# A change to a kernel

A Trainium2 kernel in raw Bass. Each change is traced through the code before it is run; then its result is given, and at the end why.

## The inputs

From the reference program:

~~~python
kernel_name = 'mk_adaln_attn_ffn_d1_seqx_r4_5e171e'
~~~

The reference program's inputs, by name, type and shape:

~~~text
x: float32 [64, 64, 512]
itok_B_1_198: int32 [64]
itok_Bx257_0_4111: int32 [64, 257]
itok_B_37_3939: int32 [64]
L0_cond_weights: float32 [200, 64, 64]
L0_attn_A_log: float32 [512, 16]
L0_attn_D: float32 [512]
L0_attn_x_proj_w: float32 [160, 512]
L0_attn_dt_proj_w: float32 [512, 128]
L0_attn_dt_proj_b: float32 [512]
L0_cond2_Wq: float32 [512, 512]
L0_cond2_Wk: float32 [256, 512]
L0_cond2_Wv: float32 [256, 512]
L0_cond2_Wo: float32 [512, 512]
L0_cond2_q_norm_scale: float32 [64]
L0_cond2_k_norm_scale: float32 [64]
L0_cond2_k_blocks: float32 [4112, 4, 16, 64]
L0_cond2_v_blocks: float32 [4112, 4, 16, 64]
L0_ffn_w_r: float32 [512]
L0_ffn_b_r: float32 []
L0_ffn_w1: float32 [512, 2048]
L0_ffn_b1: float32 [2048]
L0_ffn_w2: float32 [2048, 512]
L0_ffn_b2: float32 [512]
~~~

## The kernel

This version passes the check below. Parts that the changes do not touch are left out, as marked.

~~~python
from contextlib import ExitStack
import numpy as np
import concourse.bass as bass
from concourse import mybir
F32 = mybir.dt.float32
I32 = mybir.dt.int32
ALU = mybir.AluOpType
ACT = mybir.ActivationFunctionType
AX = mybir.AxisListType
P = 128
B, T, D = 64, 64, 512
NTOK = B * T
NCH = D // P
NST = 16
TILE = 512
NT = NTOK // TILE
GRP = 128
NG = NTOK // GRP
H, G, HD = 8, 4, 64
HALF = HD // 2
BLOCK, WINDOW, NBLK = 16, 256, 257
NROW = B // 4 * NBLK * BLOCK
QW = H * HD + H
KV = 2 * G * HD
SCALE = 256.0 ** -0.5
EPS = 1e-6
SUB = 256
RING = 5
NSLOT = 21
# ... lines 30 to 33 left out
NKEY = NSLOT * BLOCK
# ... lines 35 to 40 left out
NWC = NWS // 2
# ... lines 42 to 44 left out
DF = 4 * D
# ... lines 46 to 56 left out
def constants(sheet):
    out, at = [], 0
# ... lines 59 to 65 left out
def early_tiles(early):
    dist, q_0, rope_0 = (early[0][:, a:z] for a, z in ((0, NKEY), (NKEY, NKEY + QW), (NKEY + QW, NKEY + QW + HD)))
    q_scale, q_1, rope_1 = (early[1][:, a:z] for a, z in
                            ((0, 2 * HD), (2 * HD, 2 * HD + QW), (2 * HD + QW, 3 * HD + QW)))
    return (q_scale.rearrange("p (a d) -> p a d", a=2), dist, [q_0, q_1],
            [x.rearrange("p (a f) -> p a f", a=2) for x in (rope_0, rope_1)])
def scan_block(nc, A, S, W, out):
    with ExitStack() as ctx:
        def sb(name, shape, dt=F32):
            return ctx.enter_context(nc.sbuf_tensor(name, shape, dt))
        def sem(name):
            return ctx.enter_context(nc.semaphore(name))
        psum = ctx.enter_context(nc.psum_tensor("scan_psum", [P, 8, 512], F32))
        decay = [psum[:, 2 * i:2 * i + 2, :].rearrange("p b t -> p (b t)") for i in range(2)]
# ... lines 80 to 86 stand in the diff
        neg_a = sb("neg_a", [P, NCH * NST])
        sheet = sb("sheet", [P, NSHEET])
        tau0, tok0, off_in, win_at, own_at, dt_bias, skip_d, a_log, inv, k_scale = constants(sheet)
        w_x = sb("w_x", [P, NCH, 160])
        w_dt = sb("w_dt", [P, D])
        w_qkv = sb("w_qkv", [P, NCH, 1024])
        at = 2 * NCH * TILE
        bc = [kv_at[:, at:at + 2 * NST * SUB].rearrange("p (n k t) -> p n k t", n=NST, k=2),
# ... lines 95 to 98 left out
        x1 = [early[1][:].rearrange("p (c t) -> p c t", c=NCH), sb("x1_1", [P, NCH, SUB])]
        hid = sb("hid", [P, RING, 4, SUB])
        x1_rows = sb("x1_rows", [P, 2, D])
        f_wo, f_w1 = sb("f_wo", [P, NCH, P]), sb("f_w1", [P, NCH, SUB])
# ... lines 103 to 108 left out
        sp_a = [sb(f"sp_a{i}", [P, NCH, GRP]) for i in range(2)]
        qg = [sb(f"qg{i}", [P, QW]) for i in range(2)]
        kvg = [sb(f"kvg{i}", [P, KV]) for i in range(2)]
# ... lines 112 to 117 left out
        k_rs = sb("k_rs", [P, G])
# ... lines 119 to 121 left out
        one_ks = sb("one_ks", [P, 2, HD])
        ints, numbers = sb("ints", [P, NINT], I32), sb("numbers", [P, NINT])
        part, cond_f, len_f, lens_f = (numbers[:, a:z] for a, z in ((0, 1), (1, 1 + NG), (1 + NG, 1 + 2 * NG), (1 + 2 * NG, NINT)))
        lens_i = ints[:, 1 + 2 * NG:NINT]
        pos_f = sb("pos_f", [P, NG])
        w_idx = sb("w_idx", [P, NG], I32)
# ... lines 128 to 142 stand in the diff
        def lay(buf, at, *shape):
            n = int(np.prod(shape))
            view = buf[:, at:at + n]
            if len(shape) == 3:
                view = view.rearrange("p (a b c) -> p a b c", b=shape[1], c=shape[2])
            elif len(shape) == 2:
# ... lines 149 to 185 left out
        st_q = [sem(f"st_q{i}") for i in range(2)]
        st_kv = [sem(f"st_kv{i}") for i in range(2)]
        st_rope = sem("st_rope")
        pe_u, pe_x, pe_z, pe_res = sem("pe_u"), sem("pe_x"), sem("pe_z"), sem("pe_res")
        pe_hc, pe_kv, pe_q = sem("pe_hc"), sem("pe_kv"), sem("pe_q")
        act_u, act_dr, act_sp = sem("act_u"), sem("act_dr"), sem("act_sp")
        act_exp, act_y, act_kv, act_q = sem("act_exp"), sem("act_y"), sem("act_kv"), sem("act_q")
        dve_du, dve_dbu, dve_h = sem("dve_du"), sem("dve_dbu"), sem("dve_h")
# ... lines 194 to 198 left out
        pe_turn, act_x1 = sem("pe_turn"), sem("act_x1")
        ld_wo, ld_fw, pe_fold, act_fold = sem("ld_wo"), sem("ld_fw"), sem("pe_fold"), sem("act_fold")
        st_w, st_r = sem("st_w"), sem("st_r")
        pe_last, act_lc, act_lr = sem("pe_last"), sem("act_lc"), sem("act_lr")
        dve_ls, dve_lk = sem("dve_ls"), sem("dve_lk")
        C_AT = 11
        C_FOUND = C_AT + 3 + 2
        C_BEATS = C_FOUND + NWC
# ... lines 207 to 218 stand in the diff
            return 1 <= n <= NROUTE
        block = ctx.enter_context(nc.Block(no_gpsimd_drain=True))
        class Parts:
            def __init__(self, t, q):
# ... lines 223 to 225 left out
                self.scan = within(0, 4 * NT - 1)
                self.next_scan = within(-1, 4 * NT - 2)
                self.after_scan = within(1, 4 * NT)
# ... lines 229 to 244 left out
        def _(sp):
# ... lines 246 to 292 left out
            def quarter(t, h, q, parts):
# ... lines 294 to 315 left out
                    store_rows(s - 1, 0)
                    store_rows(s - 1, 1)
# ... lines 318 to 324 stand in the diff
                    if s < 4 * NT:
                        wait(sp, pool_k, 5 * (g + 1))
                        sp.dma_start(S["kv_new"][bass.ds(g * GRP, GRP), :], kvg[p][:]).then_inc(st_kv[p], 16)
                if isinstance(t, int) and t == 0 and q == 2:
                    sp.wait_ge(c_a, 5)
                    sp.dma_start(S["cos"], cos[:]).then_inc(st_rope, 16)
                    sp.dma_start(S["sin"], sin[:]).then_inc(st_rope, 16)
                if isinstance(t, int) and t == NT and q < 2:
# ... lines 333 to 346 stand in the diff
                if k == 0:
                    sp.wait_ge(pe_res, NCH * (2 * NT - 1))
                    sp.dma_start(dist, A["dist"]).then_inc(a_const, 16)
                else:
                    sp.wait_ge(pe_q, NG - 2)
                    sp.wait_ge(pe_kv, NG - 2)
                    for i in range(2):
                        sp.dma_start(q_scale[:, i, :], A["q_scale2"][i].partition_broadcast(P)).then_inc(a_const, 16)
                sp.wait_ge(st_q[k], 16)
                sp.dma_start(q_in[k], S["q"][k * GRP:k * GRP + GRP, :]).then_inc(ld_q[k], 16)
                sp.dma_start(rope[k][:, 0, :], S["cos"][:, k * HALF:k * HALF + HALF]).then_inc(ld_q[k], 16)
                sp.dma_start(rope[k][:, 1, :], S["sin"][:, k * HALF:k * HALF + HALF]).then_inc(ld_q[k], 16)
            for dst, src, landed in ((ints, A["ints"], s_ints), (sheet, A["sheet"], s_sheet),
# ... lines 360 to 362 left out
                sp.dma_start(dst[:], src).then_inc(landed, 16)
# ... lines 364 to 495 left out
                    pool.indirect_dma_start(kv_tile(kv_at, b)[:, c, :], None, S["kv_new"],
                                            bass.IndirectOffsetOnAxis(ap=idx_new[:, c, b:b + 1], axis=0),
                                            bounds_check=NTOK - 1, oob_is_err=False).then_inc(ld_kv[b], 16)
# ... lines 499 to 522 left out
        def _(act):
# ... lines 524 to 527 left out
            def weight_blocks(g):
# ... lines 529 to 531 left out
                for b in range(2):
                    rows = slice(64 * b, 64 * b + 64)
                    nc.scalar.copy(w_pair[p][rows, HD * b:HD * b + HD], w_rows[p][rows, :]).then_inc(wpair_ok, 1)
            def take_u(g):
                i, at = place(g)
# ... lines 537 to 547 left out
            def add_bias(g):
                i, at = place(g)
# ... lines 550 to 565 left out
            def first_softplus(hf):
                done, at = (act_sph, act_sp)[hf], slice(2 * hf, 2 * hf + 2)
# ... lines 568 to 583 left out
            def quarter(t, h, q, parts):
                s = 4 * t + q
                def exps(k):
# ... lines 587 to 595 left out
                    wait(act, dve_h, e - 1)
                    at = SUB * (q // 2)
# ... lines 598 to 604 left out
                def sums(t, q, last):
                    c, b = 2 * (q % 2) + last, q // 2
                    act.wait_ge(pe_hc, 8 * (4 * t + q) + 4 * last + 4)
                    if 4 * t + q > 1:
                        act.wait_ge(st_x1[last], 16 * (4 * t + q))
                    nc.scalar.copy(x1_rows[:, :, P * c:P * c + P],
                                   y[c % 2][:, 0:SUB].rearrange("p (g d) -> p g d", g=2)).then_inc(act_y, 1)
                def take_x1(t, q, last):
                    c, b = 2 * (q % 2) + last, q // 2
                    act.wait_ge(pe_turn, 2 * (4 * t + q) + last + 1)
                    if c == 0:
                        wait(act, pe_kv, 4 * t + 2 * b - 2)
# ... lines 617 to 622 stand in the diff
                    act.wait_ge(pe_fold, folds(n))
                    wait(act, st_r, 16 * (n - 1))
                    nc.scalar.copy(r_out[0:1, :], y[1][0:1, SUB:SUB + P]).then_inc(act_fold, 1)
                def take_q():
                    g, p = s - 2, q % 2
                    act.wait_ge(pe_q, g + 1)
                    wait(act, st_q[p], 16 * (g // 2))
                    wait(act, act_ss, 12 * (g - 1))
                    nc.scalar.copy(qg[p][:, 0:D], pro).then_inc(act_q, 1)
                def take_kv():
                    g, p = s - 3, (q + 1) % 2
                    act.wait_ge(pe_kv, g + 1)
                    wait(act, st_kv[p], 16 * (g // 2))
# ... lines 636 to 638 left out
                    nc.scalar.copy(k_raw[:].rearrange("p g d -> p (g d)"), pro[:, 0:G * HD]).then_inc(act_kv, 1)
                def query_squares(g, p, heads):
                    act.wait_ge(act_q, g + 1)
                    wait(act, act_rs, 3 * g)
                    for i in heads:
                        nc.scalar.activation(sq[:, G + i, :], qg[p][:, HD * i:HD * i + HD], ACT.Square,
                                             accum_out=n_ss[:, G + i:G + i + 1]).then_inc(act_ss, 1)
# ... lines 646 to 650 left out
                def key_rms():
                    g = s - 3
                    act.wait_ge(act_ss, 12 * (g + 1) if s < 4 * NT else 12 * g + H)
# ... lines 654 to 659 left out
                    nc.scalar.activation(n_r0[:], n_ln[:], ACT.Exp, scale=-0.5).then_inc(act_rs, 1)
                if isinstance(t, int) and t == NT:
# ... lines 662 to 676 stand in the diff
                        exps(k)
                    if s == 0 and k == 1:
# ... lines 679 to 738 left out
                        cosines(k == 6)
                    if k == (4 if s == 4 * NT - 1 else 7) and parts.third:
# ... lines 741 to 766 stand in the diff
                act.wait_ge(act_lr, 3 * n + 1)
                nc.scalar.activation(last_ln[n][:, 0:w], last_mh[n][:, 0:w], ACT.Ln, scale=-2.0).then_inc(act_lr, 1)
                act.wait_ge(act_lr, 3 * n + 2)
                nc.scalar.activation(last_r0[n][:, 0:w], last_ln[n][:, 0:w], ACT.Exp, scale=-0.5).then_inc(act_lr, 1)
# ... lines 771 to 789 left out
        def _(dve):
            done = [0]
            def link(ins):
                done[0] += 1
                ins.then_inc(c_dve, 1)
                dve.wait_ge(c_dve, done[0])
# ... lines 796 to 879 left out
            def times_b(t, h, q, k):
# ... lines 881 to 887 left out
                wait(dve, pe_hc, e + 1 - RING)
                nc.vector.tensor_tensor(hid[:, e % RING, :, :], du[:, c % 2, :].unsqueeze(1).to_broadcast([P, 4, SUB]),
                                        bc[q // 2][:, 4 * j:4 * j + 4, 0, :], ALU.mult).then_inc(dve_dbu, 1)
            def prepare(t, h, q):
                if t == q == 0:
                    dve.wait_ge(pool_dh, 2)
                elif q % 2 == 0:
                    dve.wait_ge(pool_dl, 4 * t + q + 2)
                elif t == 0 and q == 1:
                    dve.wait_ge(pool_dl, 2)
                wait(dve, dve_dbu, 8 * (4 * t + q))
# ... lines 899 to 938 stand in the diff
                for k in range(8):
                    if k == 7 and parts.next_scan:
                        prepare(*after)
                    if k < 7 and parts.scan:
                        times_b(t, h, q, k + 1)
                    if parts.scan:
# ... lines 945 to 948 left out
                        nc.vector.tensor_tensor_scan(states, decay[k % 2], states, 0.0, ALU.mult, ALU.add
                                                     ).then_inc(dve_h, 1)
# ... lines 951 to 972 left out
        def _(pe):
# ... lines 974 to 992 left out
            def take_last():
                pe.wait_ge(c_idx, C_PLACED)
                pe.wait_ge(act_z, 2)
                for n in range(SC * NWC):
                    j, c = n // NWC, n % NWC
                    mm = nc.tensor.matmul(y[1][0:KC, 0:NKC * B], placed[:, c, j, :],
                                          match[:, c, :].rearrange("p (c j b) -> p j c b", c=NKC, j=SC)[:, j, :, :],
                                          start=(n == 0), stop=(n == SC * NWC - 1))
                mm.then_inc(c_pe, 1)
# ... lines 1002 to 1014 left out
            def project_x(g):
# ... lines 1016 to 1018 left out
                at = GRP * (g % 4)
# ... lines 1020 to 1032 left out
            def quarter(t, h, q, parts):
                s = 4 * t + q
                def project_qkv(j, i):
                    g, b = s - 2, (q // 2 + 1) % 2
                    if j == 0 and i == 0:
                        pe.wait_ge(act_x1, NCH * (2 * t + q // 2))
                        pe.wait_ge(act_z, min(s + 5, NG))
# ... lines 1040 to 1044 left out
                    at = GRP * (q % 2)
                    mm = nc.tensor.matmul(pro, x1[b][:, j, at:at + GRP], w_qkv[:, j, D * i:D * i + D],
                                          start=(j == 0), stop=(j == NCH - 1))
                    if j == NCH - 1:
                        mm.then_inc((pe_q, pe_kv)[i], 1)
                def turn_x1(t, q, last):
                    c, n = 2 * (q % 2) + last, 2 * (4 * t + q) + last
                    pe.wait_ge(act_y, n + 1)
# ... lines 1053 to 1077 stand in the diff
                        pe.wait_ge(ld_fw, 16 * (s // NCH + 1))
                    mm = nc.tensor.matmul(y[0][:, SUB:2 * SUB], f_wo[:, k, :], f_w1[:, k, :], start=False,
                                          stop=(k == NCH - 1), skip_group_check=True)
                    if k == NCH - 1:
                        mm.then_inc(pe_fold, 1)
                def route():
                    pe.wait_ge(ld_wo, 16 * (s + 1))
                    for k in range(NCH):
                        mm = nc.tensor.matmul(y[1][:, SUB:SUB + P], w_r[:, k:k + 1].to_broadcast([P, P]), f_wo[:, k, :],
# ... lines 1087 to 1097 stand in the diff
                        turn_x1(*((t, q - 1) if q else (t - 1, 3)), 1)
                    if k == 5 and parts.scan:
# ... lines 1100 to 1105 stand in the diff
                            if slot == 2 + 13 * n:
                                project_u(g)
                            if slot == 6 + 13 * n:
# ... lines 1109 to 1116 stand in the diff
                                if at[i_kv] <= slot < at[i_kv] + NCH:
                                    project_qkv(slot - at[i_kv], i_kv)
                        if parts.scan:
                            yc = [y[c % 2][:, P * g:P * g + P] for g in range(2)]
                            if i == 0:
                                if k % 4 == 0:
                                    n = NCH * (2 * t + b) + c
                                    wait(pe, act_x1, n - 1)
# ... lines 1125 to 1133 left out
                                    for g in range(2):
                                        at = SUB * b + P * g
# ... lines 1136 to 1157 left out
def attention_ffn_block(nc, A, S, W, out):
    LAST = NG - 1
    NTL = NG // 4
    NH = NF // 2
    with ExitStack() as ctx:
        def sb(name, shape, dt=F32):
            return ctx.enter_context(nc.sbuf_tensor(name, shape, dt))
        def sem(name):
            return ctx.enter_context(nc.semaphore(name))
        psum = ctx.enter_context(nc.psum_tensor("attn_psum", [P, 8, 512], F32))
# ... lines 1168 to 1178 left out
        before = sb("before", [P, P])
        slot_no = sb("slot_no", [P, 1])
        at = 3 * HD + QW
# ... lines 1182 to 1186 left out
        at = NKEY + QW + HD
# ... lines 1188 to 1195 left out
        total = [sb(f"total{i}", [P, 1]) for i in range(4)]
# ... lines 1197 to 1202 left out
        r_idx = [sb(f"r_idx{i}", [P, 1], I32) for i in range(4)]
        r_own, r_gt, r_eq, r_rank = (sb(n, [P, 1]) for n in ("r_own", "r_gt", "r_eq", "r_rank"))
        keep_t = [sb(f"keep_t{i}", [P, P]) for i in range(2)]
        x_rows = [sb(f"x_rows{i}", [P, D]) for i in range(2)]
        w1, w2 = W["w1"], W["w2"]
        at = 3 * HD + QW + 2 * P
        b1, b1_half = W["early"][1][:, at:at + NF], W["early"][1][:, at + NF:at + 2 * NF]
        b2 = sb("b2", [P, D])
# ... lines 1211 to 1221 left out
        ld_xg = [sem(f"ld_xg{i}") for i in range(2)]
        pe_kq, pe_sc, pe_pt, pe_pv = sem("pe_kq"), sem("pe_sc"), sem("pe_pt"), sem("pe_pv")
        pe_a, pe_row, pe_rank, pe_xt = sem("pe_a"), sem("pe_row"), sem("pe_rank"), sem("pe_xt")
        act_kq = sem("act_kq")
        act_far, act_e, act_pt = sem("act_far"), sem("act_e"), sem("act_pt")
        act_o, act_a, act_xt = sem("act_o"), sem("act_a"), sem("act_xt")
# ... lines 1228 to 1234 stand in the diff
        dve_in, dve_hid, dve_y = sem("dve_in"), sem("dve_hid"), sem("dve_y")
        NC, NLATE = 3, 9
        block = ctx.enter_context(nc.Block())
        class Parts:
            def __init__(self, m):
                self.own = m is None or m <= LAST
                self.nxt = m is None or m < LAST
                self.load = m is None or m + 2 <= LAST
                self.prev = m is None or 1 <= m <= LAST + 1
                self.prev2 = m is None or 2 <= m <= LAST + 2
# ... lines 1245 to 1255 left out
        def p_bank(m, u):
            at = 6 if first_pairs(m) and u % 2 else 3
            return psum[0:KC, at, 0:NKC * P]
        def last_tile(t):
            return isinstance(t, int) and t == NTL - 1
        def h_bank(t, s):
            return psum[:, 1 if last_tile(t) and s % 2 else 6, :]
        def y_bank(t, tt):
            return psum[:, 2 if last_tile(t) and tt else 7, :]
# ... lines 1265 to 1300 left out
        def _(pool):
# ... lines 1302 to 1319 left out
            def gather_rows(t, tt):
                wait(pool, dve_keep, 2 * (4 * t + 2 * tt + 2))
                for h in range(2):
                    wait(pool, st_a[h], 16 * (2 * t + tt + 1))
                wait(pool, pe_xt, 2 * t + tt - 1)
                pool.indirect_dma_start(x_rows[tt][:], None, S["a"][0:2 * P * (2 * t + tt + 1), :],
                                        bass.IndirectOffsetOnAxis(ap=r_idx[(2 * t + tt) % 4][:, 0:1], axis=0)
                                        ).then_inc(ld_xg[tt], 16)
            def add_rows(t, tt):
                n = 2 * t + tt
# ... lines 1330 to 1335 stand in the diff
                        gather_rows(i - 1, 0)
                    if i == 1 and s == 7:
# ... lines 1338 to 1341 left out
                    if i > 2 and s in (1, 3):
                        add_rows(i - 3, s // 2)
# ... lines 1344 to 1351 left out
            add_rows(NTL - 3, 0)
            gather_rows(NTL - 2, 1)
            add_rows(NTL - 3, 1)
            gather_rows(NTL - 1, 0)
# ... lines 1356 to 1363 stand in the diff
            def take_q(m, h):
                act.wait_ge(pe_kq, 5 * m + 2)
                wait(act, pe_sc, 8 * (m - 1))
                for gp in range(2):
                    mv = nc.scalar.copy(
# ... lines 1369 to 1371 left out
            def take_k(m, b, gp):
                act.wait_ge(pe_kq, kq_use(m, b, gp) + 1)
                wait(act, pe_sc, 8 * m - 6 + 4 * b + 2 * gp)
                nc.scalar.copy(k_t[b][:, gp, :], k_bank).then_inc(act_kq, 1)
# ... lines 1376 to 1379 left out
            def exps(m, u):
                act.wait_ge(dve_sm, 8 * m + u + 1)
                nc.scalar.activation(prob[u % 4][:], prob[u % 4][:], ACT.Exp, bias=ntop[u % 4][:], scale=-1.0,
                                     accum_out=total[u % 4][:]).then_inc(act_e, 1)
            def take_p(m, u):
                act.wait_ge(pe_pt, 8 * m + u + 1)
                wait(act, pe_pv, 8 * m + u - 1)
                nc.scalar.copy(p_t[u % 2][:].rearrange("p c t -> p (c t)"), p_bank(m, u)).then_inc(act_pt, 1)
# ... lines 1388 to 1463 left out
        def _(dve):
# ... lines 1465 to 1521 left out
            def router_rank(m):
# ... lines 1523 to 1532 left out
                v.tensor_tensor(r_rank[:], r_gt[:], r_eq[:], ALU.add).then_inc(dve_rank, 1)
            def router_keep(m, i, j):
                h = j % 2
                rows = slice(64 * h, 64 * h + 64)
# ... lines 1537 to 1540 left out
                v.tensor_tensor_reduce(r_junk[rows, 3 * P:4 * P], keep_t[h][rows, :], tok_no[rows, :], 1.0, 0.0,
                                       ALU.mult, ALU.add, r_tok[rows, :]).then_inc(dve_tok, 1)
                dve.wait_ge(dve_tok, m + 1)
                n = 2 * i + j // 2
                wait(dve, st_y, 16 * (n - 3))
                v.tensor_scalar(r_idx[n % 4][rows, :], r_tok[rows, :], float(2 * P * n), None, ALU.add
                                ).then_inc(dve_keep, 1)
            def gelu_inner(t, s):
                dve.wait_ge(act_h, NH * t + s + 1)
                v.scalar_tensor_tensor(th[s % 2][:], th[s % 2][:], 1.0 / GELU_C, xh[s % 2][:], ALU.add, ALU.mult
                                       ).then_inc(dve_in, 1)
            def gelu_out(t, s):
                dve.wait_ge(act_th, NH * t + s + 1)
# ... lines 1554 to 1559 stand in the diff
                wait(dve, st_y, 16 * n)
                v.tensor_tensor(y_sb[:], y_bank(t, tt), b2[:], ALU.add).then_inc(dve_y, 1)
            def pair(m, i, j, parts):
                h = j % 2
                for w in range(4):
# ... lines 1565 to 1576 left out
                    if parts.second and j == 0 and w == 0:
                        late = (i - 2, NH - 1)
# ... lines 1579 to 1585 stand in the diff
                            scale_queries(m + 1, 2 * i + j // 2 + h, 1 - h)
                        if w == 1:
# ... lines 1588 to 1612 left out
        def _(pe):
# ... lines 1614 to 1630 left out
            def scores(m, h, u):
                b, gp, gq = unit(u)
                rows = slice(64 * gq, 64 * gq + 64)
# ... lines 1634 to 1758 left out
def program(nc, A, out):
    S = {}
    S["bc"] = nc.dram_tensor("bc_scratch", [NTOK // SUB, 2 * NST, SUB], F32).ap()
    S["q"] = nc.dram_tensor("q_scratch", [NTOK, QW], F32).ap()
    S["kv_new"] = nc.dram_tensor("kv_scratch", [NTOK, KV], F32).ap()
    S["cos"] = nc.dram_tensor("cos_scratch", [P, NG * HALF], F32).ap()
    S["sin"] = nc.dram_tensor("sin_scratch", [P, NG * HALF], F32).ap()
    S["w1"] = nc.dram_tensor("w1_scratch", [P, NCH, DF], F32).ap()
    S["w_or"] = nc.dram_tensor("w_or_scratch", [1, D], F32).ap()
    S["win"] = nc.dram_tensor("win_scratch", [NSLOT, B], F32).ap()
    S["wid"] = nc.dram_tensor("wid_scratch", [NWC, P], F32).ap()
    S["a"] = nc.dram_tensor("a_scratch", [NTOK, D], F32).ap()
    with ExitStack() as ctx:
        W = {"mask_at": ctx.enter_context(nc.sbuf_tensor("mask_at", [P, 1 + B], F32)),
             "idx_old": ctx.enter_context(nc.sbuf_tensor("idx_old", [KC, NKC, B], I32)),
             "idx_new": ctx.enter_context(nc.sbuf_tensor("idx_new", [KC, NKC, B], I32)),
             "ident": ctx.enter_context(nc.sbuf_tensor("ident", [P, P], F32)),
             "kv_at": ctx.enter_context(nc.sbuf_tensor("kv_at", [P, NKV * NKC * KV], F32)),
             "early": [ctx.enter_context(nc.sbuf_tensor(f"early{i}", [P, NCH * SUB], F32)) for i in range(2)]}
# ... lines 1778 to 1783 left out
        W["w1"] = ctx.enter_context(nc.sbuf_tensor("w1", [P, NCH, DF], F32))
        W["w2"] = ctx.enter_context(nc.sbuf_tensor("w2", [P, NF, D], F32))
        attention_ffn_block(nc, A, S, W, out)
def layouts(inp):
# ... lines 1788 to 1817 left out
    table = inp["itok_Bx257_0_4111"]
# ... lines 1819 to 1830 left out
    slot = 2 * np.arange(NWC) + half[:, None]
# ... lines 1832 to 1856 left out
~~~

## The check

Each version is built for the chip and then run in the instruction-level simulator with its race detector on. The run must end, and the outputs must be finite and agree with the reference within bounds. A version can fail by a data race, a semaphore race, a deadlock, NaN or inf, wrong values, a read of memory that it has not written, or a refusal by the build. The simulator fills memory that was never written with NaN and refuses most reads of bytes that still belong to an earlier tile. The race detector takes semaphore waits and drains, with what follows from them, as order. Queue order serves between TensorE's matmuls and transposes, except in the row-tile case below; on another engine it does not order a compute instruction's write after an earlier compute instruction's read, whatever the distance. It also counts as data races, when nothing orders them, two engines on one PSUM bank and 32-partition quadrant, reads included; two matmuls from different row tiles of one tiling mode into one bank and quadrant; and two Pool instructions in which different Q7 cores both read or both write the same 16 partitions, the cores being counted from each operand's start partition. A wait on an engine's compute instruction covers its earlier compute instructions. Most reads of SBUF or PSUM bytes last written under another tensor's name are refused, padding included.

## Change 1, to the kernel above

~~~diff
--- before.py
+++ after.py
@@ -80,7 +80,7 @@
         du = psum[:, 4, 0:2 * SUB].rearrange("p (c t) -> p c t", c=2)
         y = [psum[:, 5 + i, :] for i in range(2)]
         pro = psum[:, 7, :]
-        last_bank = [pro] + [psum[:, i, :] for i in range(4)]
+        last_bank = [psum[:, i, :] for i in range(4)]
         ident, kv_at, early = W["ident"], W["kv_at"], W["early"]
         a_const, ld_old, ld_q, ld_kv = (W[n] for n in ("a_const", "ld_old", "ld_q", "ld_kv"))
         diag_d = sb("diag_d", [P, NCH, P])
@@ -128,15 +128,17 @@
         w_now = [sb(f"w_now{i}", [P, 1], I32) for i in range(2)]
         hid_flat = hid[:].rearrange("p a b c -> p (a b c)")
         ang, turns = (hid_flat[:, 1024 * i:1024 * i + 1024] for i in range(2))
-        last_small = [hid_flat[:, 4096 + 64 * i:4160 + 64 * i] for i in range(5)]
+        last_small = [sp_a[0][:].rearrange("p c t -> p (c t)")[:, 112 * i:112 * i + 112] for i in range(3)]
         last_ss, last_mh, last_ln, last_r0, last_r2, last_r3, last_rs = (
-            [x[:, 8 * n:8 * n + 8] for x in last_small] for n in range(7))
-        last_raw, last_sq, last_kn, last_rot = (
-            [hid_flat[:, 1024 * i + 256 * n:1024 * i + 256 * n + 256] for i in range(1, 4)] for n in range(4))
-        last_sq += [hid_flat[:, 512 * i:512 * i + 512] for i in range(2)]
-        last_cos, last_sin = ([hid_flat[:, 4480 + 128 * i + HD * n:4480 + 128 * i + HD * n + HD] for i in range(3)]
-                              for n in range(2))
-        last_kv = f_w1[:].rearrange("p c n -> p (c n)")[:, 0:KV]
+            [x[:, 16 * n:16 * n + 16] for x in last_small] for n in range(7))
+        last_raw, last_sq, last_turn, last_sum = (
+            [hid_flat[:, 1024 * i + 256 * i * n:1024 * i + 256 * i * n + 256 * i].rearrange("p (a v) -> p a v", a=i)
+             for i in range(1, 3)] for n in range(4))
+        q_sq = hid_flat[:, 0:2 * D]
+        last_tables = sp_a[1][:].rearrange("p c t -> p (c t)")
+        last_cos, last_sin = ([last_tables[:, 128 * i + 64 * i * n:128 * i + 64 * i * n + 64 * i]
+                               .rearrange("p (a d) -> p a d", a=i) for i in range(1, 3)] for n in range(2))
+        last_kv = f_w1[:].rearrange("p c n -> p (c n)").rearrange("p (a v) -> p a v", a=2)
         cos = sb("cos", [P, NG * HALF])
         sin = sb("sin", [P, NG * HALF])
         rem = cos[:]
@@ -207,12 +209,12 @@
         C_MATCH = C_BEATS + NWC
         C_PLACED = C_MATCH + 1 + SC
         N_ZERO = 2 + NCH
-        LAST = [(NG - 3, 1), (NG - 2, 1), (NG - 1, 1), (NG - 2, 0), (NG - 1, 0)]
+        LAST_KEYS = [(NG - 3, 1), (NG - 2, 2)]
         FETCH = [(4 * NT - 3, 2), (4 * NT - 3, 4), (4 * NT - 2, 1), (4 * NT - 2, 3), (4 * NT - 2, 5),
                  (4 * NT - 1, 1), (4 * NT - 1, 3)]
         def last_out(n):
-            g, i = LAST[n]
-            return last_kv if n == 1 else (kvg if i else qg)[g % 2][:]
+            g, k = LAST_KEYS[n]
+            return last_kv if k == 2 else kvg[g % 2][:].unsqueeze(1)
         def folds(n):
             return n + min(n, NROUTE)
         def routed(n):
@@ -318,7 +320,8 @@
                 if parts.fourth:
                     g, p = s - 3, (q + 1) % 2
                     if s == 4 * NT:
-                        store_one(0)
+                        sp.wait_ge(dve_lk, 1)
+                        store_keys(NG - 3, kvg[(NG - 3) % 2][:])
                     wait(sp, act_q, g + 1)
                     wait(sp, pool_qr, g + 1)
                     sp.dma_start(S["q"][bass.ds(g * GRP, GRP), :], qg[p][:]).then_inc(st_q[p], 16)
@@ -333,14 +336,17 @@
                     attention_first(q)
                 if isinstance(t, int) and t == NT and q == 2:
                     store_last()
+            def store_keys(g, rows):
+                sp.dma_start(S["kv_new"][g * GRP:g * GRP + GRP, :], rows).then_inc(st_kv[g % 2], 16)
             def store_last():
-                for n in range(1, len(LAST)):
-                    store_one(n)
-            def store_one(n):
-                g, i = LAST[n]
-                sp.wait_ge(dve_lk, n + 1)
-                dst, done = (S["kv_new"], st_kv) if i else (S["q"], st_q)
-                sp.dma_start(dst[g * GRP:g * GRP + GRP, :], last_out(n)).then_inc(done[g % 2], 16)
+                sp.wait_ge(act_lc, 3)
+                sp.wait_ge(dve_lk, 2)
+                for i in range(2):
+                    store_keys(NG - 2 + i, last_kv[:, i, :])
+                for i in range(2):
+                    g = NG - 2 + i
+                    sp.wait_ge(dve_lk, 3 + i)
+                    sp.dma_start(S["q"][g * GRP:g * GRP + GRP, :], qg[g % 2][:]).then_inc(st_q[g % 2], 16)
             def attention_first(k):
                 q_scale, dist, q_in, rope = early_tiles(early)
                 sp.wait_ge(st_rope, 32)
@@ -617,6 +623,8 @@
                     nc.scalar.copy(x1[b][:, c, :], y[c % 2][:, 0:SUB]).then_inc(act_x1, 1)
                 def take_product(n):
                     act.wait_ge(pe_fold, folds(n) + 1)
+                    if n == 4 * NT - 1:
+                        act.wait_ge(pe_turn, 2 * n + 1)
                     wait(act, st_w, 16 * n)
                     nc.scalar.copy(f_out[:], y[0][:, SUB:2 * SUB]).then_inc(act_fold, 1)
                 def take_route(n):
@@ -662,15 +670,17 @@
                     if q == 0:
                         take_product(s - 1)
                         take_x1(t - 1, 3, 0)
-                        take_last(0)
-                        query_squares(s - 3, (q + 1) % 2, range(2, H))
+                        query_squares(s - 3, (q + 1) % 2, [2, 3])
                         last_rms(0)
+                        query_squares(s - 3, (q + 1) % 2, range(4, H))
                         sums(t - 1, 3, 1)
                         take_x1(t - 1, 3, 1)
                         key_rms()
-                        for n in range(1, len(LAST)):
-                            take_last(n)
-                            last_rms(n)
+                        take_last_keys()
+                        last_rms(1)
+                        take_last_queries(0)
+                        take_last_queries(1)
+                        last_rms(2)
                     return
                 for k in range(8):
                     if parts.scan:
@@ -741,26 +751,26 @@
                         take_q()
                     if k == 7 and parts.third:
                         query_squares(s - 2, q % 2, [0, 1])
-            def take_last(n):
-                g, i = LAST[n]
-                p = g % 2
-                if n:
-                    act.wait_ge(pe_last, n)
-                else:
-                    act.wait_ge(pe_kv, g + 1)
-                    act.wait_ge(pe_hc, 8 * 4 * NT - 1)
-                if n == 1:
-                    act.wait_ge(pe_fold, folds(4 * NT))
-                elif i:
-                    act.wait_ge(st_kv[p], 16 * (g // 2))
-                if i:
-                    nc.scalar.copy(last_out(n)[:, G * HD:KV], last_bank[n][:, G * HD:KV])
-                    nc.scalar.copy(last_raw[n], last_bank[n][:, 0:G * HD]).then_inc(act_lc, 1)
-                else:
-                    act.wait_ge(st_q[p], 16 * (g // 2))
-                    nc.scalar.copy(qg[p][:, 0:D], last_bank[n]).then_inc(act_lc, 1)
+                    if k == 7 and s == 4 * NT - 1:
+                        take_third_last()
+            def take_third_last():
+                act.wait_ge(pe_kv, NG - 2)
+                act.wait_ge(pe_hc, 8 * 4 * NT - 4)
+                act.wait_ge(st_kv[(NG - 3) % 2], 16 * ((NG - 3) // 2))
+                nc.scalar.copy(kvg[(NG - 3) % 2][:, G * HD:KV], pro[:, G * HD:KV])
+                nc.scalar.copy(last_raw[0][:, 0, :], pro[:, 0:G * HD]).then_inc(act_lc, 1)
+            def take_last_keys():
+                act.wait_ge(pe_last, 1)
+                act.wait_ge(pe_fold, folds(4 * NT))
+                nc.scalar.copy(last_raw[1], psum[:, 0:2, 0:G * HD]).then_inc(act_lc, 1)
+                nc.scalar.copy(last_kv[:, :, G * HD:KV], psum[:, 0:2, G * HD:KV]).then_inc(act_lc, 1)
+            def take_last_queries(i):
+                p = (NG - 2 + i) % 2
+                act.wait_ge(pe_last, 2 + i)
+                act.wait_ge(st_q[p], 16 * (NG // 2 - 1))
+                nc.scalar.copy(qg[p][:, 0:D], last_bank[2 + i]).then_inc(act_lc, 1)
             def last_rms(n):
-                w = G if LAST[n][1] else H
+                w = (G, 2 * G, 2 * H)[n]
                 act.wait_ge(dve_ls, n + 1)
                 nc.scalar.activation(last_mh[n][:, 0:w], last_ss[n][:, 0:w], ACT.Identity, scale=-0.5 / HD,
                                      bias=eps_half[:]).then_inc(act_lr, 1)
@@ -899,40 +909,65 @@
                 at, c = SUB * (q // 2), 2 * (q % 2)
                 nc.vector.tensor_tensor(du, delta[h][:, c:c + 2, at:at + SUB], u[h][:, c:c + 2, at:at + SUB], ALU.mult
                                         ).then_inc(dve_du, 1)
+            def last_tables_of(n):
+                g, k = LAST_KEYS[n]
+                for out, table, j in ((last_cos[n], cos, 0), (last_sin[n], sin, 1)):
+                    done = v.tensor_tensor(
+                        out.rearrange("p k (a f) -> p k a f", a=2),
+                        table[:, g * HALF:(g + k) * HALF].rearrange("p (k f) -> p k f", k=k).unsqueeze(2)
+                        .to_broadcast([P, k, 2, HALF]),
+                        one_ks[:, j, :].rearrange("p (a f) -> p a f", a=2).unsqueeze(1)
+                        .to_broadcast([P, k, 2, HALF]), ALU.mult)
+                return done
+            def newton(n, w):
+                r0, r2, r3 = (x[n][:, 0:w] for x in (last_r0, last_r2, last_r3))
+                dve.wait_ge(act_lr, 3 * n + 3)
+                link(v.tensor_tensor(r2, r0, r0, ALU.mult))
+                link(v.tensor_tensor(r3, r2, last_mh[n][:, 0:w], ALU.mult))
+                return r0, r3
+            def last_keys(n):
+                g, k = LAST_KEYS[n]
+                w = k * G
+                raw, sq_, turned, total = last_raw[n], last_sq[n], last_turn[n], last_sum[n]
+                heads = [x.rearrange("p k (g d) -> p k g d", g=G) for x in (raw, turned, total)]
+                dve.wait_ge(act_lc, n + 1)
+                link(v.tensor_tensor(sq_, raw, raw, ALU.mult))
+                v.reduce_sum(last_ss[n][:, 0:w], sq_.rearrange("p k (g d) -> p (k g) d", g=G), AX.X).then_inc(dve_ls, 1)
+                if n == 0:
+                    link(last_tables_of(0))
+                for i in range(k):
+                    for j in range(2):
+                        v.tensor_tensor(heads[1][:, i, :, HALF * j:HALF * j + HALF],
+                                        heads[0][:, i, :, HALF * (1 - j):HALF * (1 - j) + HALF],
+                                        last_sin[n][:, i, HALF * j:HALF * j + HALF].unsqueeze(1)
+                                        .to_broadcast([P, G, HALF]), ALU.mult)
+                for i in range(k):
+                    straight = v.tensor_tensor(heads[2][:, i], heads[0][:, i], last_cos[n][:, i, :].unsqueeze(1)
+                                               .to_broadcast([P, G, HD]), ALU.mult)
+                link(straight)
+                link(v.tensor_tensor(total, total, turned, ALU.add))
+                r0, r3 = newton(n, w)
+                rs = last_rs[n][:, 0:w]
+                link(v.scalar_tensor_tensor(rs, r3, 1.5, r0, ALU.add, ALU.mult))
+                v.tensor_tensor(last_out(n)[:, :, 0:G * HD].rearrange("p k (g d) -> p k g d", g=G), heads[2],
+                                rs.rearrange("p (k g) -> p k g", k=k).unsqueeze(3).to_broadcast([P, k, G, HD]),
+                                ALU.mult).then_inc(dve_lk, 1)
+            def last_queries():
+                for i in range(2):
+                    raw = qg[(NG - 2 + i) % 2][:, 0:D]
+                    dve.wait_ge(act_lc, 4 + i)
+                    squares = v.tensor_tensor(q_sq[:, D * i:D * i + D], raw, raw, ALU.mult)
+                link(squares)
+                v.reduce_sum(last_ss[2], q_sq.rearrange("p (h d) -> p h d", h=2 * H), AX.X).then_inc(dve_ls, 1)
+                r0, r3 = newton(2, 2 * H)
+                for i in range(2):
+                    v.scalar_tensor_tensor(qg[(NG - 2 + i) % 2][:, D:QW], r3[:, H * i:H * i + H], 1.5,
+                                           r0[:, H * i:H * i + H], ALU.add, ALU.mult).then_inc(dve_lk, 1)
             def last_groups():
-                for n, (g, i) in enumerate(LAST):
-                    p, w = g % 2, G if i else H
-                    raw = last_raw[n] if i else qg[p][:, 0:D]
-                    dve.wait_ge(act_lc, n + 1)
-                    link(v.tensor_tensor(last_sq[n], raw, raw, ALU.mult))
-                    v.reduce_sum(last_ss[n][:, 0:w], last_sq[n].rearrange("p (h d) -> p h d", h=w), AX.X
-                                 ).then_inc(dve_ls, 1)
-                    if i:
-                        for out, table, j in ((last_cos[n], cos, 0), (last_sin[n], sin, 1)):
-                            k_table = v.tensor_tensor(
-                                out.rearrange("p (a f) -> p a f", a=2),
-                                table[:, g * HALF:g * HALF + HALF].unsqueeze(1).to_broadcast([P, 2, HALF]),
-                                one_ks[:, j, :].rearrange("p (a f) -> p a f", a=2), ALU.mult)
-                        link(k_table)
-                    r0, r2, r3, rs = (x[n][:, 0:w] for x in (last_r0, last_r2, last_r3, last_rs))
-                    dve.wait_ge(act_lr, 3 * n + 3)
-                    link(v.tensor_tensor(r2, r0, r0, ALU.mult))
-                    link(v.tensor_tensor(r3, r2, last_mh[n][:, 0:w], ALU.mult))
-                    if not i:
-                        v.scalar_tensor_tensor(qg[p][:, D:QW], r3, 1.5, r0, ALU.add, ALU.mult).then_inc(dve_lk, 1)
-                        continue
-                    link(v.scalar_tensor_tensor(rs, r3, 1.5, r0, ALU.add, ALU.mult))
-                    k_in, k_on, k_by, k_to = (x.rearrange("p (g d) -> p g d", g=G) for x in
-                                              (raw, last_kn[n], last_rot[n], last_out(n)[:, 0:G * HD]))
-                    link(v.tensor_tensor(k_on, k_in, rs.unsqueeze(2).to_broadcast([P, G, HD]), ALU.mult))
-                    for j in range(2):
-                        k_half = v.tensor_tensor(k_by[:, :, HALF * j:HALF * j + HALF],
-                                                 k_on[:, :, HALF * (1 - j):HALF * (1 - j) + HALF],
-                                                 last_sin[n][:, HALF * j:HALF * j + HALF].unsqueeze(1)
-                                                 .to_broadcast([P, G, HALF]), ALU.mult)
-                    link(k_half)
-                    link(v.tensor_tensor(k_in, k_on, last_cos[n].unsqueeze(1).to_broadcast([P, G, HD]), ALU.mult))
-                    v.tensor_tensor(k_to, k_in, k_by, ALU.add).then_inc(dve_lk, 1)
+                last_keys(0)
+                link(last_tables_of(1))
+                last_keys(1)
+                last_queries()
             def quarter(t, h, q, parts):
                 s = 4 * t + q
                 after = (t, h, q + 1) if q < 3 else (t + 1, 1 - h, 0)
@@ -1053,25 +1088,23 @@
                     for g in range(2):
                         mm = nc.tensor.transpose(y[c % 2][:, P * g:P * g + P], x1_rows[:, g, P * c:P * c + P], ident[:])
                     mm.then_inc(pe_turn, 1)
-                def last_start(j):
-                    g, i = LAST[1]
-                    at = GRP * (g % 2)
-                    if j == 0:
-                        pe.wait_ge(act_x1, NCH * 2 * NT - 1)
+                def last_keys(i, j):
+                    if j < 2 and i == j == 0:
+                        pe.wait_ge(act_x1, NCH * (2 * NT - 1) + 2)
                         pe.wait_ge(dve_h, 32 * NT - 1)
-                    nc.tensor.matmul(last_bank[1], x1[1][:, j, at:at + GRP], w_qkv[:, j, D * i:D * i + D],
-                                     start=(j == 0), stop=False)
-                def last_groups():
-                    pe.wait_ge(act_x1, NCH * 2 * NT)
-                    for n in range(1, len(LAST)):
-                        g, i = LAST[n]
-                        at = GRP * (g % 2)
-                        if n == 3:
-                            pe.wait_ge(dve_h, 32 * NT)
-                        for j in range(NCH - 1 if n == 1 else 0, NCH):
-                            mm = nc.tensor.matmul(last_bank[n], x1[1][:, j, at:at + GRP], w_qkv[:, j, D * i:D * i + D],
-                                                  start=(j == 0), stop=(j == NCH - 1))
+                    if j > 1 and i == 0:
+                        pe.wait_ge(act_x1, NCH * (2 * NT - 1) + j + 1)
+                    mm = nc.tensor.matmul(last_bank[i], x1[1][:, j, GRP * i:GRP * i + GRP], w_qkv[:, j, D:2 * D],
+                                          start=(j == 0), stop=(j == NCH - 1))
+                    if i and j == NCH - 1:
                         mm.then_inc(pe_last, 1)
+                def last_queries(i):
+                    if i == 0:
+                        pe.wait_ge(dve_h, 32 * NT)
+                    for j in range(NCH):
+                        mm = nc.tensor.matmul(last_bank[2 + i], x1[1][:, j, GRP * i:GRP * i + GRP], w_qkv[:, j, 0:D],
+                                              start=(j == 0), stop=(j == NCH - 1))
+                    mm.then_inc(pe_last, 1)
                 def product(k):
                     if k == 0:
                         pe.wait_ge(ld_wo, 16 * (s + 1))
@@ -1087,11 +1120,12 @@
                                               start=False, stop=(k == NCH - 1), skip_group_check=True)
                     mm.then_inc(pe_fold, 1)
                 if isinstance(t, int) and t == NT and q == 0:
-                    last_start(0)
+                    last_keys(1, 2)
                     turn_x1(t - 1, 3, 1)
-                    last_start(1)
-                    last_start(2)
-                    last_groups()
+                    for i in range(2):
+                        last_keys(i, 3)
+                    for i in range(2):
+                        last_queries(i)
                 for k in range(8):
                     c, b, e = 2 * (q % 2) + k // 4, q // 2, 8 * s + k
                     if k == 1 and parts.scan and parts.after_scan:
@@ -1100,6 +1134,12 @@
                         turn_x1(t, q, 0)
                     if k == 2 and routed(s):
                         route()
+                    if s == 4 * NT - 1 and k == 6:
+                        for j in range(2):
+                            for i in range(2):
+                                last_keys(i, j)
+                    if s == 4 * NT - 1 and k == 7:
+                        last_keys(0, 2)
                     for i in range(4):
                         slot = 4 * k + i
                         for n, g in enumerate(parts.first):
@@ -1109,8 +1149,9 @@
                                 project_x(g)
                             if slot == 11 + 13 * n:
                                 project_dt(g)
-                        if parts.scan and 20 <= slot < 24:
-                            product(slot - 20)
+                        fold_at = 8 if s == 4 * NT - 1 else 20
+                        if parts.scan and fold_at <= slot < fold_at + NCH:
+                            product(slot - fold_at)
                         if parts.third:
                             at = (4, 14) if s == 4 * NT - 1 else (16, 23)
                             for i_kv in range(2):
@@ -1228,7 +1269,7 @@
         dve_qc, dve_qt, dve_q, dve_mask = sem("dve_qc"), sem("dve_qt"), sem("dve_q"), sem("dve_mask")
         dve_sm, dve_sh, dve_p = sem("dve_sm"), sem("dve_sh"), sem("dve_p")
         dve_rc, dve_s, dve_rank, dve_keep = sem("dve_rc"), sem("dve_s"), sem("dve_rank"), sem("dve_keep")
-        dve_tok = sem("dve_tok")
+        dve_tok, dve_xs = sem("dve_tok"), sem("dve_xs")
         st_y = sem("st_y")
         pe_h, pe_y = sem("pe_h"), sem("pe2_y")
         act_h, act_th = sem("act_h"), sem("act_th")
@@ -1330,6 +1371,17 @@
                 pool.wait_ge(dve_y, n + 1)
                 pool.indirect_dma_start(out, bass.IndirectOffsetOnAxis(ap=r_idx[n % 4][:, 0:1], axis=0), y_sb[:], None,
                                         compute_op=ALU.add).then_inc(st_y, 16)
+            def gather_sums(tt):
+                n = 2 * NTL - 2 + tt
+                pool.wait_ge(pe_xt, n + 1)
+                pool.indirect_dma_start(x_rows[tt][:], None, out,
+                                        bass.IndirectOffsetOnAxis(ap=r_idx[n % 4][:, 0:1], axis=0)
+                                        ).then_inc(ld_xg[tt], 16)
+            def put_rows(tt):
+                n = 2 * NTL - 2 + tt
+                pool.wait_ge(dve_y, n + 1)
+                pool.indirect_dma_start(out, bass.IndirectOffsetOnAxis(ap=r_idx[n % 4][:, 0:1], axis=0), x_rows[tt][:], None
+                                        ).then_inc(st_y, 16)
             def eight(i):
                 for s in range(NKV):
                     if s == (3 if i == 1 else 5):
@@ -1356,8 +1408,10 @@
             add_rows(NTL - 2, 0)
             gather_rows(NTL - 1, 1)
             add_rows(NTL - 2, 1)
-            add_rows(NTL - 1, 0)
-            add_rows(NTL - 1, 1)
+            for tt in range(2):
+                gather_sums(tt)
+            for tt in range(2):
+                put_rows(tt)
             pool.wait_ge(st_y, 16 * 2 * NTL)
         @block.scalar
         def _(act):
@@ -1554,6 +1608,13 @@
                 wait(dve, pe_y, 2 * t)
                 v.scalar_tensor_tensor(ffn_hid[:, 2 * s:2 * s + 2, :], th[s % 2][:], 1.0, xh[s % 2][:], ALU.add, ALU.mult
                                        ).then_inc(dve_hid, 1)
+            def add_sums(tt):
+                dve.wait_ge(ld_xg[tt], 16 * (NTL + 1))
+                v.tensor_tensor(x_rows[tt][:], x_rows[tt][:], b2[:], ALU.add).then_inc(dve_xs, 1)
+            def take_last_y(tt):
+                dve.wait_ge(dve_xs, tt + 1)
+                dve.wait_ge(pe_y, 2 * NTL - 1 + tt)
+                v.tensor_tensor(x_rows[tt][:], y_bank(NTL - 1, tt), x_rows[tt][:], ALU.add).then_inc(dve_y, 1)
             def take_y(t, tt):
                 n = 2 * t + tt
                 dve.wait_ge(pe_y, n + 1)
@@ -1579,7 +1640,12 @@
                     if late:
                         gelu_inner(*late)
                     if parts.second and j in (1, 2):
-                        if w == 0:
+                        if w == 0 and j == 1 and last_tile(i - 2):
+                            add_sums(0)
+                            add_sums(1)
+                        if w == 0 and last_tile(i - 2):
+                            take_last_y(j - 1)
+                        elif w == 0:
                             take_y(i - 2, j - 1)
                     if parts.nxt:
                         if w == 0:
~~~

### Trace

**1. Hunks in order.**
- `last_bank` becomes PSUM banks 0 to 3; bank 7 (`pro`) leaves the list.
- Small statistics move from `hid_flat` to `sp_a[0]` and tables to `sp_a[1]`; `last_raw`, `last_sq`, `last_turn`, `last_sum` and `q_sq` lie in `hid_flat`; `last_kv` covers all of `f_w1`.
- `LAST` becomes `LAST_KEYS`, three jobs: group 29 keys, groups 30 and 31 keys, then queries.
- SP gets `store_keys`, with waits on `dve_lk` and `act_lc`.
- ACT: a `pe_turn` wait in `take_product`, a new tail order, `take_third_last` and its siblings.
- DVE: `last_keys`, `newton`, `last_queries`.
- PE: key matmuls begin at s=31, k=6; the last `product` moves to slot 8.
- Attention: `dve_xs`; the last two `add_rows` become `gather_sums`, DVE adds and `put_rows`.

**2. Layouts.** NT=8, NG=32. `last_small` takes 3·112=336 of 512 columns and seven 16-wide fields fill 112. Tables use 128 to 512. `last_raw` and its siblings for i=1 take 1024 to 2048 (ring slot 1), and for i=2 take 2048 to 4096 (slots 2 and 3). `q_sq` is slot 0. Slot users are e=251→1, 252→2, 253→3, 255→0. `take_third_last` writes slot 1 after `act.wait_ge(pe_hc, 8 * 4 * NT - 4)`, which is 252, so e=251 has been read. The others follow `pe_last`, which follows e=255 on PE. The layout holds.

**3. Are banks 0 and 1 free at k=6?** `decay[0]` is banks 0 and 1, used at even k. PE waits for `dve_h` ≥ 255, so scan e=254 is done and with it the last even-k reader. Exps at k=7 use banks 2 and 3, which `last_queries` enters after `dve_h` ≥ 256. Each bank has its own `start=(j == 0)`, so the interleaved groups keep separate zero regions.

**4. Does PE at k=7 deadlock?** `last_keys(0, 2)` waits `act_x1` ≥ 63, from `take_x1(7,3,0)` in the ACT tail. Before it ACT needs `pe_kv` 30 (slot 17), `pe_hc` 252, `pe_fold` (product by slot 11), `pe_turn` 63 (k=5) and `st_w` 496. None needs PE past k=7. `last_keys(1, 2)` carries no wait but follows that one on PE. `last_keys(0, 3)` needs 64, after `turn_x1(7,3,1)` and `sums`, which need `pe_hc` 256, already issued. No cycle appears.

**5. Product at k=2.** It writes `y[0][:, SUB:]` with `start=False`. The start line for y at k=0 lies in omitted lines, so exact flags are not printed. At k=5 the transpose clears bits, not data, as the Trainium skill's PSUM page states for `first_mm`, so the finished product survives. The copy of it waits `pe_turn` 63, which keeps ACT off bank 5 during the transposes; afterwards k=6 and k=7 write `y[1]`.

**6. Counts.** `act_lc`: third-last 1, raw keys 2, V 3, queries 4 and 5. DVE waits 1, 2, 4, 5; SP waits 3. `dve_lk`: 1, 2, 3, 4 against SP's 1, 2, 3+i. `act_lr` runs 3 per job. `st_q` ≥ 240 covers 15 earlier stores of each parity, group 29 included. `st_kv[1]` ≥ 224 covers groups 1 to 27. All agree.

**7. Key arithmetic.** Rotation is applied before the per-head factor `rs`; the factor is common to a head, so the result is equal. `link(straight)` covers the unlinked `turned` writes before the sum. The operands have three free dimensions at most, and PSUM is not a second input.

**8. Attention tail, registers of order.** `gather_sums(tt)` waits `pe_xt` ≥ 15+tt, so `x_rows[tt]` has been consumed. `ld_xg` ≥ 16·9 marks landing. `add_sums(0)` and `add_sums(1)` precede `take_last_y(0)`, so both gathers have landed before `put_rows(0)`. `dve_xs` orders the read after the add. Values equal old `out` + y + b2.

**9. Are the accesses to `out` ordered?** Formerly every add was serial: `take_y` has `wait(dve, st_y, 16 * n)` before writing `y_sb`, so add n was issued after add n−1 landed. Now `add_rows(NTL - 2, 1)` (n=13) issues its accumulate, and next on Pool comes `pool.wait_ge(pe_xt, n + 1)` with n=14. Reaching `pe_xt` 15 needs the gathered rows of n=14, whose gather was issued before that accumulate. It says nothing about `st_y` reaching 224. So `gather_sums(0)` reads `out` while the accumulate of n=13 may be in flight. The DMA page of the Trainium skill says that DMAs on one queue are not ordered; only the completion semaphore orders them.

**10. The two puts.** `put_rows(0)` waits `dve_y` 15 and `put_rows(1)` waits `dve_y` 16. `take_last_y(1)` waits `dve_xs` and `pe_y`, not `st_y`. Both scatters name all of `out` and may overlap in time.

**11. Does disjointness save it?** Indices are `r_tok + 2P*n`, so the real rows of n=13, 14 and 15 fall in separate 256-row blocks, and values come out right. The operands, however, name the whole of `out`. The kernel's other overlapped gather narrows its source, `S["a"][0:2 * P * (2 * t + tt + 1), :]`, beside a wait for exactly those rows, which suggests that the declared range is what counts. Here no narrowing is made and the serial wait is gone. If indices are resolved row by row, nothing collides.

**12. Weighing.** The scan half closes on printed waits. The open place is `out`: first `gather_sums(0)` against the n=13 accumulate, then put against put. The forecast is a data race on DRAM, with a pass left possible if the detector goes by actual rows.

Verdict before the run: it fails with a data race (chance of passing: 45 in 100).

### Result

The version passed the check.

## Why change 1 passed

A near version failed with a data race:

~~~text
PsumBankConflict: PSUM bank conflict (core 0): Activation READ(scan_psum) and the earlier PE WRITE(scan_psum) both use PSUM bank 5, partitions 0-31, and nothing orders them: the earlier instruction is PE instruction #3359 and engine Activation is only synchronized with PE instructions through #3351.
Prior Instruction I-11804 :  PE Matmult out=[dt.float32@scan_psum_set+2688:[[4096, 128], [1, 128]]] in=[dt.float32@ident_set:[[128, 128], [1, 128]], dt.float32@x1_rows_set+768:[[1024, 128], [1, 128]]] start_tensor_calc=True stop_tensor_calc=True is_transpose=True tile_size=(128, 128) tile_position=(0, 0)  update:S[pe_turn]++1
[cut]
~~~

From that version to this one:

~~~diff
--- before.py
+++ after.py
@@ -624,4 +624,6 @@
                 def take_product(n):
                     act.wait_ge(pe_fold, folds(n) + 1)
+                    if n == 4 * NT - 1:
+                        act.wait_ge(pe_turn, 2 * n + 1)
                     wait(act, st_w, 16 * n)
                     nc.scalar.copy(f_out[:], y[0][:, SUB:2 * SUB]).then_inc(act_fold, 1)
~~~

The riskiest place is PSUM bank 5. At s = 31, `fold_at = 8 if s == 4 * NT - 1 else 20` moves the last `product` to slots 8 to 11, k = 2. Its `pe_fold` then fires before `turn_x1(t, q, 0)`, which transposes into `y[0]`, the same bank, at k = 5. At slots 20 to 23 the product followed that transpose on PE, so the `pe_fold` wait covered it.

`act.wait_ge(pe_turn, 2 * n + 1)`, 63 for n = 31, restores the order. The near version lacks only these two lines. Its message names an Activation read against a PE transpose updating `pe_turn`: offset 2688 is 5·512 + 128, the second half of `y[0]`'s transpose, and `x1_rows` offset 768 is g = 1, c = 2. The reader is likely `take_product`'s copy of `y[0][:, SUB:2 * SUB]`. Different columns do not help: the rule, in the message and the PSUM page, is per bank and quadrant. Later printed transposes use c = 3, `y[1]`.

On `out`, rows are `r_tok` plus 2P·n, so n = 13, 14 and 15 touch separate blocks. Each put follows its own gather through `ld_xg`, `dve_xs` and `dve_y`.

On a chip. No chip run of this version is shown, and a pass in the simulator leaves that open.

The trace in hindsight. Step 11 went wrong, and step 12 built the forecast on it. "which suggests that the declared range is what counts" was drawn from the narrowed source `S["a"][0:2 * P * (2 * t + tt + 1), :]` and never established. The same step had the answer: `float(2 * P * n)` puts n = 13 in rows 3328 to 3583, n = 14 in 3584 to 3839 and n = 15 in 3840 to 4095. The DMA page's accumulate warning concerns another access "of the same bytes", and these share none.

Step 9 is right that nothing printed makes `gather_sums(0)` wait for the n = 13 accumulate, but order is needed only where rows meet. The pass fits row-by-row checking; no run shown isolates that.

Step 5 did find the deciding wait and its purpose, yet step 12 did not name it as the riskiest access. The counts in steps 2, 3, 4 and 6 stand on recount.

To carry over. When a matmul group is moved earlier on PE, check which later PE writes to the same PSUM bank its semaphore used to cover for the reader. For indirect DMAs whose serial wait is dropped, compare the indexed rows before calling a race.
